# A change to a kernel

A Trainium2 kernel in raw Bass. Each change is traced through the code before it is run; then its result is given, and at the end why.

## The kernel

This version passes the check below. Parts that the changes do not touch are left out, as marked.

~~~python
from contextlib import ExitStack
import concourse.bass as bass
from concourse import mybir
F32 = mybir.dt.float32
BF16 = mybir.dt.bfloat16
I32 = mybir.dt.int32
ALU = mybir.AluOpType
ACT = mybir.ActivationFunctionType
AX_X = mybir.AxisListType.X
ds = bass.ds
P = 128
N = 6250
D = 128
E = 100000
H = 8
DH = D // H
FF = 512
FC = FF // P
EA = 16
HALF = E // 2
EPS = 1e-5
BIG = 1e30
TILES = -(-N // P)
GRP = 7
GROUPS = TILES // GRP
LAST = N - (TILES - 1) * P
NPAD = TILES * P
G = 4
CH = G * P
VT = 2 * TILES
BASE1 = -(-(HALF + CH) // CH) * CH
END1 = BASE1 + HALF
AW = DH + 1
RW = H * AW
LW = D + 1
U = 6
LAG = 4
TR, TC = 88, 3
TE = TR * TC
ITERS = -(-((E + (CH - 1) * (TILES + 1)) // CH + LAG) // U)
assert ITERS * U + LAG <= TE
BASE = 8
EP, EQ = 125, 400
def gnn_kernel(nc, x, src, dst, ea, wq, wk, wv, w0, ln1g, ln1b, fc1w, fc1b, fc2w, fc2b, ln2g, ln2b,
               req, w1f, b1f, w2f, b2f, w1b, b1b, w2b, b2b, wu, bu, eps, out):
    with ExitStack() as ctx:
        def dram(name, shape, dt):
            return nc.dram_tensor(name, shape, dt, kind="Internal").ap()
        def sb(name, shape, dt=F32):
            return ctx.enter_context(nc.sbuf_tensor(name, shape, dt))
        def sem(name):
            return ctx.enter_context(nc.semaphore(name))
        kv_tab = dram("kv_tab", (NPAD, 2 * D), F32)
        y_tab = dram("y_tab", (2 * NPAD, D), F32)
        d0 = dram("d0", (E + CH + 1,), F32)
        pen0 = dram("pen0", (E + CH + 1,), F32)
# ... lines 57 to 62 left out
        xs = sb("xs", [P, TILES * D])
        ident = sb("ident", [P, P])
        ident_neg = sb("ident_neg", [H, H])
        iota_row = sb("iota_row", [P, P])
        iota_col = sb("iota_col", [P, 1])
# ... lines 68 to 75 left out
        w1blk = sb("w1blk", [G * EA + 1, 2 * CH])
# ... lines 77 to 88 left out
        tab_sb = [sb(f"tab_sb{l}", [1, 4 * TE], I32) for l in range(2)]
        iters_sb = sb("iters_sb", [1, 4], I32)
        nj = [sb(f"nj{l}", [P, TE]) for l in range(2)]
        pj = sb("pj", [P, TE])
        mark = sb("mark", [P, 4])
        reql_one = sb("reql_one", [1, G * EA + 1])
        ARENA = 38200
        arena = sb("arena", [P, ARENA])
        top = [0]
        def carve(n, start=None):
            if start is not None:
                top[0] = start
            a = arena[:, top[0]:top[0] + n]
            top[0] += n
            assert top[0] <= ARENA, top[0]
            return a
        PENW = CH + 8
        acc0 = carve((TILES + 1) * RW, 0)
        qsp = carve(TILES * 3 * D // 2).bitcast(BF16)
        zero0 = top[0]
        contrib = carve(2 * (H + G * RW))
        prod = carve(2 * CH)
        kts = carve(2 * CH)
        scr = carve(2 * CH)
        fmx = carve(2 * CH)
        cmx = carve(2 * CH)
        ucar = carve(2)
        pen = carve(3 * PENW)
# ... lines 117 to 119 left out
        zero1 = top[0]
        st = carve(U * CH // 2).bitcast(BF16)
        drow = carve(3 * CH)
        dcol = carve(U * G)
        idx = carve(U * G).bitcast(I32)
        rsc = carve(H)
        atmp = carve(RW)
# ... lines 127 to 133 left out
        dsti = carve(2 * EQ).bitcast(I32)
# ... lines 135 to 137 left out
        fill = carve(2 * CH)
        filli = carve(CH).bitcast(I32)
        assert top[0] <= TILES * RW
        carve(0, zero1 + U * CH // 2 + 3 * CH + 2 * U * G + H + RW)
# ... lines 142 to 148 left out
        cum = carve(VT)
        spos = carve(VT)
        hotv = carve(VT)
        col = carve(8 * TC)
        tbe = carve(16 * 2 + 8)
# ... lines 154 to 165 left out
        acc1 = carve((VT + 1) * LW, 0)
        late = max(top[0], (TILES + 1) * RW + 17000)
        con1 = carve(3 * G * LW, late)
        eaT = carve(2 * P)
# ... lines 170 to 186 left out
        ps = ctx.enter_context(nc.psum_tensor("ps", [P, 8 * 512], F32))
        def bank(b, n=1):
            return ps[:, b * 512:(b + n) * 512]
# ... lines 190 to 194 left out
        s_pre = sem("s_pre"); s_dst_out = sem("s_dst_out"); s_prev = sem("s_prev"); s_pen = sem("s_pen")
        s_cnt = sem("s_cnt"); s_seg = sem("s_seg"); s_tab = sem("s_tab"); s_tabo = sem("s_tabo")
        s_tabi = sem("s_tabi"); s_arr = sem("s_arr"); s_ea = sem("s_ea"); s_eac = sem("s_eac"); s_dv = sem("s_dv")
        s_init = sem("s_init"); s_bank = sem("s_bank"); s_pj = sem("s_pj"); s_xcp = sem("s_xcp"); s_wu = sem("s_wu"); s_mark = sem("s_mark")
        l_ld = [sem(f"l_ld{k}") for k in range(U)]
        l_ix = [sem(f"l_ix{k}") for k in range(U)]
        l_g = [sem(f"l_g{k}") for k in range(U)]
        l_hot = sem("l_hot"); l_kq = sem("l_kq"); l_kt = sem("l_kt"); l_kc = sem("l_kc"); l_prod = sem("l_prod"); l_s = sem("l_s")
        l_scr = sem("l_scr"); l_f = sem("l_f"); l_c = sem("l_c"); l_d = sem("l_d"); l_e = sem("l_e")
        l_pv = sem("l_pv"); l_agg = sem("l_agg"); l_acc = sem("l_acc"); l_over = sem("l_over"); m_over = sem("m_over")
# ... lines 205 to 220 left out
        v3 = lambda a, b: a.rearrange("p (b c) -> p b c", b=b)
        def bases(eng, *pairs):
            for s_, lag in pairs:
                eng.sem_inc(s_, BASE - lag)
        def linker(eng, s_):
            made = eng.alloc_register("made")
            eng.reg_mov(made, 0)
            def link(ins, apart=False):
                ins.then_inc(s_, 1)
                eng.reg_add(made, made, 1)
                if apart:
                    eng.wait_ge(s_, 1)
                eng.wait_ge(s_, made)
            return link
        @block.sync
        def _(sp):
# ... lines 237 to 246 left out
            sp.dma_start(one(d0[0:1]), fill[0:1, 0:1]).then_inc(s_arr, 16)
            sp.dma_start(one(d0[E + 1:E + 1 + CH]), fill[0:1, 0:CH]).then_inc(s_arr, 16)
            sp.dma_start(one(pen0[E:E + CH + 1]), fill[1:2, 0:CH + 1]).then_inc(s_arr, 16)
            sp.dma_start(one(i0[E:E + CH]), filli[0:1, 0:CH]).then_inc(s_arr, 16)
            gap = BASE1 - HALF
            sp.dma_start(one(d1[HALF:BASE1]), fill[0:1, 0:gap]).then_inc(s_ea, 16)
            sp.dma_start(one(d1[END1:END1 + CH]), fill[0:1, 0:CH]).then_inc(s_ea, 16)
            sp.dma_start(one(i1[HALF:BASE1]), fill[2:3, 0:gap].bitcast(I32)).then_inc(s_ea, 16)
            sp.dma_start(one(i1[END1:END1 + CH]), filli[0:1, 0:CH]).then_inc(s_ea, 16)
            sp.dma_start(ea1[HALF:BASE1, :].rearrange("(p a) f -> p (a f)", p=16),
                         fill[4:20, 0:gap * EA // 16]).then_inc(s_ea, 16)
            sp.dma_start(ea1[END1:END1 + CH, :].rearrange("(p a) f -> p (a f)", p=16),
                         fill[4:20, 0:CH * EA // 16]).then_inc(s_ea, 16)
            sp.wait_ge(s_pre, 1)
            sp.dma_start(d0[1:1 + E].rearrange("(h p c) -> p h c", h=2, c=EQ), v3(dstf, 2)[0:EP]).then_inc(s_dst_out, 16)
            sp.dma_start(i0[0:E].rearrange("(h p c) -> p h c", h=2, c=EQ), v3(srci, 2)[0:EP]).then_inc(s_arr, 16)
            for h, b in ((0, 0), (1, BASE1)):
                sp.dma_start(d1[b:b + HALF].rearrange("(p c) -> p c", c=EQ), v3(dstf, 2)[0:EP, h, :]).then_inc(s_ea, 16)
            sp.wait_ge(s_arr, 16 * 5)
            sp.wait_ge(s_dst_out, 16)
            sp.dma_start(v3(dprev, 2)[0:EP], d0[0:E].rearrange("(h p c) -> p h c", h=2, c=EQ)).then_inc(s_prev, 16)
            sp.wait_ge(s_pen, 2)
            sp.dma_start(pen0[0:E].rearrange("(h p c) -> p h c", h=2, c=EQ), v3(dprev, 2)[0:EP]).then_inc(s_arr, 16)
# ... lines 270 to 279 left out
            for l in range(2):
                sp.dma_start(tabs[l].rearrange("(p c) f -> p c f", p=TR),
                             tbe[0:TR, 16 * l:16 * l + 12].bitcast(I32).rearrange("p (c f) -> p c f", c=TC)).then_inc(s_tabo, 16)
                sp.dma_start(negs[l].rearrange("(p c) -> p c", p=TR), tbe[0:TR, 32 + 4 * l:32 + 4 * l + TC]).then_inc(s_tabo, 16)
            sp.wait_ge(s_tabo, 64)
            for l in range(2):
                sp.dma_start(tab_sb[l][:, :], tabs[l].rearrange("(a e) f -> a (e f)", a=1)).then_inc(s_tabi, 16)
                sp.dma_start(nj[l][:, :], negs[l].rearrange("(a e) -> a e", a=1).to_broadcast([P, TE])).then_inc(s_tabi, 16)
            for h, b in ((0, 0), (1, BASE1)):
                sp.dma_start(ea1[b:b + HALF, :].rearrange("(p c) f -> p (c f)", p=EP),
                             ea[h * HALF:(h + 1) * HALF, :].rearrange("(p c) f -> p (c f)", p=EP)).then_inc(s_eac, 16)
            sp.wait_ge(s_tabi, 64)
            sp.wait_ge(s_arr, 16 * 6)
            sp.wait_ge(s_init, 3)
            n0 = sp.value_load(iters_sb[0:1, 0:1], min_val=1, max_val=ITERS)
            free6 = sp.alloc_register("free6")
            free3 = sp.alloc_register("free3")
            sp.reg_mov(free6, BASE - U + 1)
            sp.reg_mov(free3, BASE - 3 + 1)
            with sp.Fori(0, n0) as i:
                for u in range(U):
                    off = sp.value_load(tab_sb[0][0:1, ds(4 * (i * U + (u + LAG)), 1)], min_val=0, max_val=E)
                    sp.wait_ge(s_init, 3)
                    sp.wait_ge(l_pv, free6)
                    sp.dma_start(v3(idx, U)[:, u, :], i0[ds(off, CH)].rearrange("(p g) -> p g", g=G)).then_inc(l_ix[u], 16)
                    sp.dma_start(v3(dcol, U)[:, u, :], d0[ds(off + 1, CH)].rearrange("(p g) -> p g", g=G)).then_inc(l_ld[u], 16)
                    sp.wait_ge(s_init, 3)
                    sp.wait_ge(l_c, free3)
                    sp.dma_start(v3(drow, 3)[:, u % 3, :],
                                 d0[ds(off + 1, CH)].rearrange("(a n) -> a n", a=1).to_broadcast([P, CH])).then_inc(l_ld[u], 16)
                    sp.dma_start(v3(pen, 3)[0:H, u % 3, 0:CH],
                                 pen0[ds(off, CH)].rearrange("(a n) -> a n", a=1).to_broadcast([H, CH])).then_inc(l_ld[u], 16)
                    sp.reg_add(free6, free6, 1)
                    sp.reg_add(free3, free3, 1)
# ... lines 314 to 325 left out
            sp.reg_mov(free6, BASE - U + 1)
# ... lines 327 to 350 left out
        def _(pool):
# ... lines 352 to 386 left out
            pool.wait_ge(s_arr, 16 * 6)
            pool.wait_ge(s_ea, 16 * 10)
            g.memset(acc0, 0.0).then_inc(s_init, 1)
            pool.wait_ge(s_qs, GROUPS + 1)
            pool.wait_ge(s_kvo, 16 * GROUPS)
# ... lines 392 to 394 left out
            pool.wait_ge(s_tabi, 64)
            pool.sem_inc(s_init, 1)
            pool.wait_ge(s_init, 3)
            slot_free = pool.alloc_register("slot_free")
            landed = pool.alloc_register("landed")
            pool.reg_mov(slot_free, BASE - U + 1)
            pool.reg_mov(landed, 16)
# ... lines 402 to 446 left out
        def _(act):
# ... lines 448 to 485 left out
            a.activation(w2u[:, 0:2 * D], bank(2)[:, 0:2 * D], ACT.Copy).then_inc(s_wcp, 1)
            a.activation(dbu[:, :], bank(3)[0:3, 0:D], ACT.Copy).then_inc(s_wcp, 1)
            act.wait_ge(s_init, 3)
            n0 = act.value_load(iters_sb[0:1, 0:1], min_val=1, max_val=ITERS)
            bases(act, (l_kc, 0), (l_scr, 1), (l_e, 2))
            con_s = v3(contrib, 2)
            with act.Fori(0, n0) as i:
                for u in range(U):
                    act.wait_ge(l_kt, i * U + (u + 1 + BASE))
                    act.wait_ge(l_prod, i * U + (u - 2 + 1 + BASE))
                    a.activation(v3(kts, 2)[:, u % 2, :], bank(2 + u % 2), ACT.Copy).then_inc(l_kc, 1)
                    act.wait_ge(l_s, i * U + (u - 1 + 1 + BASE))
                    a.activation(v3(scr, 2)[0:H, (u - 1) % 2, :], bank(4)[0:H, :], ACT.Copy).then_inc(l_scr, 1)
                    act.wait_ge(l_d, i * U + (u - 2 + 1 + BASE))
                    act.wait_ge(l_agg, i * U + (u - 4 + 1 + BASE))
                    dps = bank(5)[:, 0:40]
                    c = con_s[:, (u - 2) % 2, :]
                    a.activation(c[:, H:].rearrange("p (g h w) -> p g h w", g=G, h=H)[:, :, :, DH],
                                 dps[:, 0:G * H].rearrange("p (g h) -> p g h", g=G), ACT.Exp)
                    a.activation(c[0:1, 0:H], dps[0:1, G * H:G * H + H], ACT.Exp).then_inc(l_e, 1)
            a.activation(mark[:, 2:3], eps_ln[:, :], ACT.Copy).then_inc(l_over, 1)
            act.wait_ge(l_over, 3)
            act.sem_inc(n_ys, 1)
            with act.Fori(0, GROUPS) as i:
# ... lines 510 to 554 left out
        def _(pe):
# ... lines 556 to 599 left out
            bases(pe, (l_kt, 0), (l_kq, 0), (l_s, 1), (l_d, 2), (l_agg, 3))
            with pe.Fori(0, n0) as i:
                for u in range(U):
                    tile = pe.value_load(tab_sb[0][0:1, ds(4 * (i * U + (u + LAG)) + 1, 1)], min_val=0, max_val=TILES - 1)
                    pe.wait_ge(l_g[u], (i + 1) * (16 * G))
                    pe.wait_ge(l_kc, i * U + (u - 2 + 1 + BASE))
                    for t in range(G):
                        last = tp(bank(2 + u % 2)[:, t * P:(t + 1) * P], kv_s[:, u, t, 0:D], ident[:, :])
                    last.then_inc(l_kt, 1)
                    pe.wait_ge(l_hot, i * U + (u + 1 + BASE))
                    pe.wait_ge(l_prod, i * U + (u - 2 + 1 + BASE))
                    for k in range(3):
                        last = mm(bank(u % 2), qsp[:, ds(tile * (3 * D) + k * D, D)], st_s[:, u, :], start=(k == 0), stop=(k == 2))
                    last.then_inc(l_kq, 1)
                    pe.wait_ge(l_prod, i * U + (u - 1 + 1 + BASE))
                    pe.wait_ge(l_scr, i * U + (u - 2 + 1 + BASE))
                    mm(bank(4)[0:H, :], blockones[:, :], v3(prod, 2)[:, (u - 1) % 2, :]).then_inc(l_s, 1)
                    pe.wait_ge(l_c, i * U + (u - 2 + 1 + BASE))
                    pe.wait_ge(l_e, i * U + (u - 3 + 1 + BASE))
                    dps = bank(5)[:, 0:40]
                    sc = v3(scr, 2)[0:H, (u - 2) % 2, :].rearrange("h (p g) -> h g p", g=G)
                    cm = v3(cmx, 2)[0:H, (u - 2) % 2, :].rearrange("h (p g) -> h g p", g=G)
                    for t in range(G):
                        mm(dps[:, t * H:(t + 1) * H], sc[:, t, :], ident[0:H, 0:H], start=True, stop=False)
                        mm(dps[:, t * H:(t + 1) * H], cm[:, t, :], ident_neg[:, :], start=False, stop=True)
                    mm(dps[0:1, G * H:G * H + H], ucar[0:H, (u - 2) % 2:(u - 2) % 2 + 1], ident[0:H, 0:H], start=True, stop=False)
                    mm(dps[0:1, G * H:G * H + H], cm[:, 0, 0:1], ident_neg[:, :], start=False, stop=True).then_inc(l_d, 1)
                    pe.wait_ge(l_pv, i * U + (u - 3 + 1 + BASE))
                    pe.wait_ge(l_acc, i * U + (u - 5 + 1 + BASE))
# ... lines 629 to 632 left out
                    for t in range(1, G):
                        last = mm(agg[:, H:], hot[:, t, :], c[:, H + t * RW:H + (t + 1) * RW], start=False, stop=(t == G - 1))
                    last.then_inc(l_agg, 1)
            mm(bank(1)[0:1, 0:1], ones[:, 0:1], ones[:, 0:1]).then_inc(l_over, 1)
            pe.wait_ge(l_over, 3)
            with pe.Fori(0, GROUPS) as i:
                pe.wait_ge(n_a, i + 1)
# ... lines 640 to 678 left out
            with pe.Fori(0, n1) as i:
                for u in range(U):
                    way = pe.value_load(tab_sb[1][0:1, ds(4 * (i * U + (u + LAG - 1)) + 3, 1)], min_val=0, max_val=1)
# ... lines 682 to 687 left out
                    mm(bank(1 + (u - 1) % 2), v3(eaT, 2)[0:G * EA + 1, (u - 1) % 2, :], w1blk[:, ds(way * CH, CH)]).then_inc(m_u, 1)
# ... lines 689 to 715 left out
        def _(dve):
# ... lines 717 to 726 left out
            v.memset(sel3[:, 2:3], 1.0).then_inc(s_blk, 1)
            v.memset(eps_ln[:, :], EPS).then_inc(s_blk, 1)
            dve.wait_ge(s_const, 8)
            ts(ident_neg[:, :], ident[0:H, 0:H], -1.0, None, ALU.mult).then_inc(s_blk, 1)
            dve.wait_ge(s_dst, 32)
            d3 = v3(dstf, 2)
            v.tensor_copy(dstf[0:EP], dsti[0:EP]).then_inc(s_pre, 1)
            dve.wait_ge(s_pre, 1)
            ts(srcb[0:EP], v3(srci, 2)[0:EP, 1, :], float(NPAD), None, ALU.add).then_inc(s_pen, 1)
            dve.wait_ge(s_pool, 7)
            with dve.Fori(0, TILES) as i:
# ... lines 738 to 756 left out
            for l in (1, 0):
# ... lines 758 to 784 left out
                link(ts(below, k, 0.0, float(nv), ALU.is_lt, ALU.mult))
# ... lines 786 to 801 left out
                v.tensor_copy(entry[:, :, 1], tile)
                v.tensor_copy(entry[:, :, 2], which)
                v.tensor_copy(entry[:, :, 3], way)
                link(ts(tbe[0:TR, 32 + 4 * l:32 + 4 * l + TC], tile, -float(P), None, ALU.mult))
            dve.sem_inc(s_tab, 1)
            dve.wait_ge(s_tabi, 64)
            ts(pj[:, :], nj[0][:, :], -1.0, iota_col[:, :], ALU.mult, ALU.add).then_inc(s_pj, 1)
            dve.wait_ge(s_pj, 1)
# ... lines 810 to 816 left out
            bases(dve, (l_hot, 0), (l_prod, 1), (l_f, 2), (l_c, 2), (l_pv, 3), (l_acc, 4))
# ... lines 818 to 820 left out
            F, C, SC = v3(fmx, 2), v3(cmx, 2), v3(scr, 2)
            con_s = v3(contrib, 2)
            with dve.Fori(0, n0) as i:
                for u in range(U):
                    dve.wait_ge(l_ld[u], (i + 1) * 48)
                    entry = i * U + (u + LAG)
                    ts(v3(st, U)[:, u, :], v3(drow, 3)[:, u % 3, :], pj[:, ds(entry, 1)], None, ALU.is_equal)
                    for t in range(G):
                        last = ts(hot[:, u, t, :], iota_row[:, :], v3(dcol, U)[:, u, t:t + 1], nj[0][:, ds(entry, 1)],
                                  ALU.subtract, ALU.is_equal)
                    last.then_inc(l_hot, 1)
                    dve.wait_ge(l_kc, i * U + (u - 1 + 1 + BASE))
                    dve.wait_ge(l_kq, i * U + (u - 1 + 1 + BASE))
                    tt(v3(prod, 2)[:, (u - 1) % 2, :].rearrange("d (p g) -> d p g", g=G),
                       bank((u - 1) % 2).rearrange("d (p g) -> d p g", g=G),
                       v3(kts, 2)[:, (u - 1) % 2, :].rearrange("d (g p) -> d p g", g=G), ALU.mult).then_inc(l_prod, 1)
                    w = (u - 2) % 2
                    dve.wait_ge(l_scr, i * U + (u - 2 + 1 + BASE))
                    dve.wait_ge(l_c, i * U + (u - 3 + 1 + BASE))
                    before = F[0:H, 1 - w, CH - 1:CH]
                    pn = pen_s[0:H, (u - 2) % 3, :]
                    tt(ucar[0:H, w:w + 1], before, pn[:, 0:1], ALU.add)
                    v.tensor_tensor_scan(F[0:H, w, :], pn[:, 0:CH], SC[0:H, w, :], before, op0=ALU.add, op1=ALU.max).then_inc(l_f, 1)
                    dve.wait_ge(l_f, i * U + (u - 2 + 1 + BASE))
                    v.tensor_tensor_scan(C[0:H, w, ::-1], pn[:, CH:0:-1], F[0:H, w, ::-1], -BIG, op0=ALU.add, op1=ALU.max).then_inc(l_c, 1)
                    dve.wait_ge(l_e, i * U + (u - 3 + 1 + BASE))
# ... lines 847 to 849 left out
                    for t in range(G):
                        last = tt(rows_[:, t, :, 0:DH], kv_s[:, (u - 3) % U, t, D:2 * D].rearrange("p (h w) -> p h w", h=H),
                                  rows_[:, t, :, DH:AW].to_broadcast([P, H, DH]), ALU.mult)
                    last.then_inc(l_pv, 1)
                    into = dve.value_load(tab_sb[0][0:1, ds(4 * (i * U + u) + 2, 1)], min_val=0, max_val=TILES)
                    sums = acc0[:, ds(into * RW, RW)].rearrange("p (h w) -> p h w", h=H)
                    agg = bank(6 + (u - 4) % 2)[:, 0:H + RW]
                    dve.wait_ge(l_agg, i * U + (u - 4 + 1 + BASE))
                    dve.wait_ge(l_acc, i * U + (u - 5 + 1 + BASE))
                    link(ts(rsc, agg[:, 0:H], 1.0, None, ALU.add))
                    at = atmp.rearrange("p (h w) -> p h w", h=H)
                    link(tt(at, sums, rsc[:, :, None].to_broadcast([P, H, AW]), ALU.mult))
                    tt(sums, at, agg[:, H:].rearrange("p (h w) -> p h w", h=H), ALU.add).then_inc(l_acc, 1)
            v.memset(mark[:, 0:1], 0.0).then_inc(l_over, 1)
            dve.wait_ge(l_over, 3)
            def normalise(to, t3, var, sdev, got, std_, mv_, sd_, rs_, inc=None):
                for t in range(GRP):
                    last = v.bn_stats(std_[:, t * 6:(t + 1) * 6], t3[:, t, :])
                link(last, apart=True)
                for t in range(GRP):
                    last = v.bn_aggr(mv_[:, 2 * t:2 * t + 2], std_[:, t * 6:(t + 1) * 6])
                last.then_inc(var, 1)
                dve.wait_ge(sdev, got)
                link(v.reciprocal(rs_, sd_))
                for t in range(GRP):
                    last = ts(to[:, t, :], t3[:, t, :], mv_[:, 2 * t:2 * t + 1], rs_[:, t:t + 1], ALU.subtract, ALU.mult)
                return last
# ... lines 877 to 907 left out
            with dve.Fori(0, n1) as i:
                for u in range(U):
# ... lines 910 to 916 left out
                    dve.wait_ge(m_con, i * U + (u - 3 + 1 + BASE))
                    tt(v3(hid, 2)[:, (u - 1) % 2, :], bank(1 + (u - 1) % 2), v3(yg, U)[:, (u - 1) % U, :], ALU.add).then_inc(m_hid, 1)
                    into = dve.value_load(tab_sb[1][0:1, ds(4 * (i * U + (u + LAG - 3)) + 2, 1)], min_val=0, max_val=VT)
                    dve.wait_ge(m_agg, i * U + (u - 3 + 1 + BASE))
                    dve.wait_ge(m_acc, i * U + (u - 4 + 1 + BASE))
                    sums = acc1[:, ds(into * LW, LW)]
                    tt(sums, sums, bank(3 + 2 * ((u - 3) % 2))[:, 0:LW], ALU.add).then_inc(m_acc, 1)
            d33, f3, o3 = v3(deg3, GRP), v3(fin, GRP), v3(fout, GRP)
            v.memset(mark[:, 1:2], 0.0).then_inc(m_over, 1)
# ... lines 926 to 937 left out
_INS = ['x', 'src', 'dst', 'edge_attr_16', 'L0_gnn_Wq', 'L0_gnn_Wk', 'L0_gnn_Wv', 'L0_gnn_W0', 'L0_gnn_ln1_g',
# ... lines 939 to 941 left out
_OUTS = [((6250, 128), 'float32')]
def kernel(**inputs):
# ... lines 944 to 949 left out
    for name in _INS:
        a = _np.ascontiguousarray(inputs[name])
        arrays[f"in_{name}_dram"] = a
        args.append(nc.dram_tensor(f"in_{name}_dram", a.shape, _mybir.dt.from_np(a.dtype), kind="ExternalInput").ap())
    for i, (shape, dtype) in enumerate(_OUTS):
        dt = _mybir.dt.from_np(_np.dtype(dtype))
        args.append(nc.dram_tensor(f"out_{i}_dram", shape, dt, kind="ExternalOutput").ap())
# ... lines 957 to 961 left out
~~~

## The check

Each version is built for the chip and then run in the instruction-level simulator with its race detector on. The run must end, and the outputs must be finite and agree with the reference within bounds. A version can fail by a data race, a semaphore race, a deadlock, NaN or inf, wrong values, a read of memory that it has not written, or a refusal by the build. The simulator fills memory that was never written with NaN and refuses most reads of bytes that still belong to an earlier tile.

## Change 1, to the kernel above

~~~diff
--- before.py
+++ after.py
@@ -30,6 +30,7 @@
 VT = 2 * TILES
 BASE1 = -(-(HALF + CH) // CH) * CH
 END1 = BASE1 + HALF
+CP = 32
 AW = DH + 1
 RW = H * AW
 LW = D + 1
@@ -60,9 +61,11 @@
         ea1 = dram("ea1", (END1 + CH, EA), F32)
         tabs = [dram(f"tab{l}", (TE, 4), I32) for l in range(2)]
         negs = [dram(f"neg{l}", (TE,), F32) for l in range(2)]
+        keeps = dram("keeps", (TE,), F32)
+        dm0 = dram("dm0", (E + CH,), F32)
         xs = sb("xs", [P, TILES * D])
         ident = sb("ident", [P, P])
-        ident_neg = sb("ident_neg", [H, H])
+        minus = sb("minus", [CP + H, H])
         iota_row = sb("iota_row", [P, P])
         iota_col = sb("iota_col", [P, 1])
         ones = sb("ones", [P, P])
@@ -89,7 +92,7 @@
         tab_sb = [sb(f"tab_sb{l}", [1, 4 * TE], I32) for l in range(2)]
         iters_sb = sb("iters_sb", [1, 4], I32)
         nj = [sb(f"nj{l}", [P, TE]) for l in range(2)]
-        pj = sb("pj", [P, TE])
+        keep = sb("keep", [P, TE])
         mark = sb("mark", [P, 4])
         reql_one = sb("reql_one", [1, G * EA + 1])
         ARENA = 38200
@@ -109,9 +112,9 @@
         contrib = carve(2 * (H + G * RW))
         prod = carve(2 * CH)
         kts = carve(2 * CH)
-        scr = carve(2 * CH)
+        stk = carve(2 * CH)
         fmx = carve(2 * CH)
-        cmx = carve(2 * CH)
+        cur = carve(2 * RW)
         ucar = carve(2)
         pen = carve(3 * PENW)
         s_hot = carve(U * CH)
@@ -122,6 +125,7 @@
         drow = carve(3 * CH)
         dcol = carve(U * G)
         idx = carve(U * G).bitcast(I32)
+        dcr = carve(G)
         rsc = carve(H)
         atmp = carve(RW)
         xT = carve(GRP * P, zero1 - U * kvw)
@@ -135,10 +139,11 @@
         dstf = carve(2 * EQ)
         dprev = carve(2 * EQ)
         cmpj = dsti.bitcast(F32)
+        dstm = carve(2 * EQ)
         fill = carve(2 * CH)
         filli = carve(CH).bitcast(I32)
         assert top[0] <= TILES * RW
-        carve(0, zero1 + U * CH // 2 + 3 * CH + 2 * U * G + H + RW)
+        carve(0, zero1 + U * CH // 2 + 3 * CH + 2 * U * G + G + H + RW)
         cnt = carve(VT)
         kcol = carve(TC)
         iota_u = carve(64)
@@ -150,7 +155,7 @@
         spos = carve(VT)
         hotv = carve(VT)
         col = carve(8 * TC)
-        tbe = carve(16 * 2 + 8)
+        tbe = carve(16 * 2 + 12)
         av = carve(GRP * D, (TILES + 1) * RW)
         rden = carve(GRP * H)
         nT = carve(GRP * P)
@@ -201,7 +206,7 @@
         l_g = [sem(f"l_g{k}") for k in range(U)]
         l_hot = sem("l_hot"); l_kq = sem("l_kq"); l_kt = sem("l_kt"); l_kc = sem("l_kc"); l_prod = sem("l_prod"); l_s = sem("l_s")
         l_scr = sem("l_scr"); l_f = sem("l_f"); l_c = sem("l_c"); l_d = sem("l_d"); l_e = sem("l_e")
-        l_pv = sem("l_pv"); l_agg = sem("l_agg"); l_acc = sem("l_acc"); l_over = sem("l_over"); m_over = sem("m_over")
+        l_pv = sem("l_pv"); l_agg = sem("l_agg"); l_acc = sem("l_acc"); l_over = sem("l_over"); l_dcr = sem("l_dcr"); l_rsc = sem("l_rsc"); l_at = sem("l_at"); m_over = sem("m_over")
         n_a = sem("n_a"); n_aTp = sem("n_aTp"); n_aT = sem("n_aT"); n_emb = sem("n_emb")
         n_var = sem("n_var"); n_sd = sem("n_sd"); n_h1 = sem("n_h1"); n_hTp = sem("n_hTp")
         n_hT = sem("n_hT"); n_f1 = sem("n_f1"); n_f1s = sem("n_f1s"); n_f2 = sem("n_f2")
@@ -222,6 +227,10 @@
         def bases(eng, *pairs):
             for s_, lag in pairs:
                 eng.sem_inc(s_, BASE - lag)
+        def counter(eng, name, start):
+            c = eng.alloc_register(name)
+            eng.reg_mov(c, start)
+            return c
         def linker(eng, s_):
             made = eng.alloc_register("made")
             eng.reg_mov(made, 0)
@@ -248,6 +257,7 @@
             sp.dma_start(one(d0[E + 1:E + 1 + CH]), fill[0:1, 0:CH]).then_inc(s_arr, 16)
             sp.dma_start(one(pen0[E:E + CH + 1]), fill[1:2, 0:CH + 1]).then_inc(s_arr, 16)
             sp.dma_start(one(i0[E:E + CH]), filli[0:1, 0:CH]).then_inc(s_arr, 16)
+            sp.dma_start(one(dm0[E:E + CH]), fill[0:1, 0:CH]).then_inc(s_arr, 16)
             gap = BASE1 - HALF
             sp.dma_start(one(d1[HALF:BASE1]), fill[0:1, 0:gap]).then_inc(s_ea, 16)
             sp.dma_start(one(d1[END1:END1 + CH]), fill[0:1, 0:CH]).then_inc(s_ea, 16)
@@ -257,12 +267,13 @@
                          fill[4:20, 0:gap * EA // 16]).then_inc(s_ea, 16)
             sp.dma_start(ea1[END1:END1 + CH, :].rearrange("(p a) f -> p (a f)", p=16),
                          fill[4:20, 0:CH * EA // 16]).then_inc(s_ea, 16)
-            sp.wait_ge(s_pre, 1)
+            sp.wait_ge(s_pre, 3)
             sp.dma_start(d0[1:1 + E].rearrange("(h p c) -> p h c", h=2, c=EQ), v3(dstf, 2)[0:EP]).then_inc(s_dst_out, 16)
             sp.dma_start(i0[0:E].rearrange("(h p c) -> p h c", h=2, c=EQ), v3(srci, 2)[0:EP]).then_inc(s_arr, 16)
+            sp.dma_start(dm0[0:E].rearrange("(h p c) -> p h c", h=2, c=EQ), v3(dstm, 2)[0:EP]).then_inc(s_arr, 16)
             for h, b in ((0, 0), (1, BASE1)):
                 sp.dma_start(d1[b:b + HALF].rearrange("(p c) -> p c", c=EQ), v3(dstf, 2)[0:EP, h, :]).then_inc(s_ea, 16)
-            sp.wait_ge(s_arr, 16 * 5)
+            sp.wait_ge(s_arr, 16 * 7)
             sp.wait_ge(s_dst_out, 16)
             sp.dma_start(v3(dprev, 2)[0:EP], d0[0:E].rearrange("(h p c) -> p h c", h=2, c=EQ)).then_inc(s_prev, 16)
             sp.wait_ge(s_pen, 2)
@@ -281,36 +292,33 @@
                 sp.dma_start(tabs[l].rearrange("(p c) f -> p c f", p=TR),
                              tbe[0:TR, 16 * l:16 * l + 12].bitcast(I32).rearrange("p (c f) -> p c f", c=TC)).then_inc(s_tabo, 16)
                 sp.dma_start(negs[l].rearrange("(p c) -> p c", p=TR), tbe[0:TR, 32 + 4 * l:32 + 4 * l + TC]).then_inc(s_tabo, 16)
-            sp.wait_ge(s_tabo, 64)
+            sp.dma_start(keeps.rearrange("(p c) -> p c", p=TR), tbe[0:TR, 40:40 + TC]).then_inc(s_tabo, 16)
+            sp.wait_ge(s_tabo, 80)
+            sp.dma_start(keep[:, :], keeps.rearrange("(a e) -> a e", a=1).to_broadcast([P, TE])).then_inc(s_tabi, 16)
             for l in range(2):
                 sp.dma_start(tab_sb[l][:, :], tabs[l].rearrange("(a e) f -> a (e f)", a=1)).then_inc(s_tabi, 16)
                 sp.dma_start(nj[l][:, :], negs[l].rearrange("(a e) -> a e", a=1).to_broadcast([P, TE])).then_inc(s_tabi, 16)
             for h, b in ((0, 0), (1, BASE1)):
                 sp.dma_start(ea1[b:b + HALF, :].rearrange("(p c) f -> p (c f)", p=EP),
                              ea[h * HALF:(h + 1) * HALF, :].rearrange("(p c) f -> p (c f)", p=EP)).then_inc(s_eac, 16)
-            sp.wait_ge(s_tabi, 64)
-            sp.wait_ge(s_arr, 16 * 6)
+            sp.wait_ge(s_tabi, 80)
+            sp.wait_ge(s_arr, 16 * 8)
             sp.wait_ge(s_init, 3)
             n0 = sp.value_load(iters_sb[0:1, 0:1], min_val=1, max_val=ITERS)
-            free6 = sp.alloc_register("free6")
-            free3 = sp.alloc_register("free3")
-            sp.reg_mov(free6, BASE - U + 1)
-            sp.reg_mov(free3, BASE - 3 + 1)
+            used = counter(sp, "used", BASE - 2)
             with sp.Fori(0, n0) as i:
                 for u in range(U):
                     off = sp.value_load(tab_sb[0][0:1, ds(4 * (i * U + (u + LAG)), 1)], min_val=0, max_val=E)
+                    off2 = sp.value_load(tab_sb[0][0:1, ds(4 * (i * U + (u + LAG - 2)), 1)], min_val=0, max_val=E)
                     sp.wait_ge(s_init, 3)
-                    sp.wait_ge(l_pv, free6)
+                    sp.wait_ge(l_pv, used)
                     sp.dma_start(v3(idx, U)[:, u, :], i0[ds(off, CH)].rearrange("(p g) -> p g", g=G)).then_inc(l_ix[u], 16)
                     sp.dma_start(v3(dcol, U)[:, u, :], d0[ds(off + 1, CH)].rearrange("(p g) -> p g", g=G)).then_inc(l_ld[u], 16)
-                    sp.wait_ge(s_init, 3)
-                    sp.wait_ge(l_c, free3)
                     sp.dma_start(v3(drow, 3)[:, u % 3, :],
-                                 d0[ds(off + 1, CH)].rearrange("(a n) -> a n", a=1).to_broadcast([P, CH])).then_inc(l_ld[u], 16)
-                    sp.dma_start(v3(pen, 3)[0:H, u % 3, 0:CH],
-                                 pen0[ds(off, CH)].rearrange("(a n) -> a n", a=1).to_broadcast([H, CH])).then_inc(l_ld[u], 16)
-                    sp.reg_add(free6, free6, 1)
-                    sp.reg_add(free3, free3, 1)
+                                 dm0[ds(off, CH)].rearrange("(a n) -> a n", a=1).to_broadcast([P, CH])).then_inc(l_ld[u], 16)
+                    sp.dma_start(v3(pen, 3)[0:H, (u - 2) % 3, 0:CH],
+                                 pen0[ds(off2, CH)].rearrange("(a n) -> a n", a=1).to_broadcast([H, CH])).then_inc(l_ld[u], 16)
+                    sp.reg_add(used, used, 1)
             sp.sem_inc(n_yfree, 1)
             with sp.Fori(0, GROUPS) as i:
                 sp.wait_ge(n_ys, i + 2)
@@ -323,7 +331,7 @@
             sp.wait_ge(s_ea, 16 * 10)
             sp.wait_ge(s_eac, 32)
             n1 = sp.value_load(iters_sb[0:1, 1:2], min_val=1, max_val=ITERS)
-            sp.reg_mov(free6, BASE - U + 1)
+            free6 = counter(sp, "free6", BASE - U + 1)
             with sp.Fori(0, n1) as i:
                 for u in range(U):
                     off = sp.value_load(tab_sb[1][0:1, ds(4 * (i * U + (u + LAG)), 1)], min_val=0, max_val=END1)
@@ -384,7 +392,7 @@
             pool.wait_ge(s_pen, 2)
             pool.wait_ge(s_prev, 16)
             pool.wait_ge(s_dst_out, 16)
-            pool.wait_ge(s_arr, 16 * 6)
+            pool.wait_ge(s_arr, 16 * 8)
             pool.wait_ge(s_ea, 16 * 10)
             g.memset(acc0, 0.0).then_inc(s_init, 1)
             pool.wait_ge(s_qs, GROUPS + 1)
@@ -392,13 +400,11 @@
             g.memset(kv[:, (U - 1) * kvw:], 0.0).then_inc(s_kz, 1)
             g.memset(kv[:, (U - 3) * kvw:(U - 1) * kvw], 0.0).then_inc(s_kz, 1)
             pool.wait_ge(s_kz, 2)
-            pool.wait_ge(s_tabi, 64)
+            pool.wait_ge(s_tabi, 80)
             pool.sem_inc(s_init, 1)
             pool.wait_ge(s_init, 3)
-            slot_free = pool.alloc_register("slot_free")
-            landed = pool.alloc_register("landed")
-            pool.reg_mov(slot_free, BASE - U + 1)
-            pool.reg_mov(landed, 16)
+            slot_free = counter(pool, "slot_free", BASE - 2)
+            landed = counter(pool, "landed", 16)
             n0 = pool.value_load(iters_sb[0:1, 0:1], min_val=1, max_val=ITERS)
             kv_s = kv.rearrange("p (u g d) -> p u g d", u=U, g=G)
             with pool.Fori(0, n0):
@@ -487,22 +493,36 @@
             a.activation(dbu[:, :], bank(3)[0:3, 0:D], ACT.Copy).then_inc(s_wcp, 1)
             act.wait_ge(s_init, 3)
             n0 = act.value_load(iters_sb[0:1, 0:1], min_val=1, max_val=ITERS)
-            bases(act, (l_kc, 0), (l_scr, 1), (l_e, 2))
+            for s_, below in ((l_kc, 0), (l_scr, 0), (l_e, 0), (l_dcr, 1), (l_rsc, 1)):
+                act.sem_inc(s_, BASE - below)
+            last_ = counter(act, "act_last", BASE)
+            now = counter(act, "act_now", BASE + 1)
+            landed_ = counter(act, "act_landed", 48)
             con_s = v3(contrib, 2)
             with act.Fori(0, n0) as i:
                 for u in range(U):
-                    act.wait_ge(l_kt, i * U + (u + 1 + BASE))
-                    act.wait_ge(l_prod, i * U + (u - 2 + 1 + BASE))
+                    into = act.value_load(tab_sb[0][0:1, ds(4 * (i * U + u) + 2, 1)], min_val=0, max_val=TILES * RW)
+                    act.wait_ge(l_ld[u], landed_)
+                    a.activation(dcr, v3(dcol, U)[:, u, :], ACT.Identity, bias=nj[0][:, ds(i * U + (u + LAG), 1)]).then_inc(l_dcr, 1)
+                    act.wait_ge(l_kt, now)
+                    act.wait_ge(l_prod, last_)
                     a.activation(v3(kts, 2)[:, u % 2, :], bank(2 + u % 2), ACT.Copy).then_inc(l_kc, 1)
-                    act.wait_ge(l_s, i * U + (u - 1 + 1 + BASE))
-                    a.activation(v3(scr, 2)[0:H, (u - 1) % 2, :], bank(4)[0:H, :], ACT.Copy).then_inc(l_scr, 1)
-                    act.wait_ge(l_d, i * U + (u - 2 + 1 + BASE))
-                    act.wait_ge(l_agg, i * U + (u - 4 + 1 + BASE))
+                    act.wait_ge(l_agg, last_)
+                    kp = keep[:, ds(i * U + u, 1)]
+                    a.activation(rsc, bank(6 + (u - 4) % 2)[:, 0:H], ACT.Identity, scale=kp, bias=kp).then_inc(l_rsc, 1)
+                    act.wait_ge(l_s, now)
+                    a.activation(v3(stk, 2)[0:H, (u - 1) % 2, :], bank(4)[0:H, :], ACT.Copy).then_inc(l_scr, 1)
+                    act.wait_ge(l_d, now)
                     dps = bank(5)[:, 0:40]
                     c = con_s[:, (u - 2) % 2, :]
                     a.activation(c[:, H:].rearrange("p (g h w) -> p g h w", g=G, h=H)[:, :, :, DH],
                                  dps[:, 0:G * H].rearrange("p (g h) -> p g h", g=G), ACT.Exp)
                     a.activation(c[0:1, 0:H], dps[0:1, G * H:G * H + H], ACT.Exp).then_inc(l_e, 1)
+                    act.wait_ge(l_acc, now)
+                    a.activation(acc0[:, ds(into, RW)], v3(cur, 2)[:, u % 2, :], ACT.Copy)
+                    act.reg_add(last_, last_, 1)
+                    act.reg_add(now, now, 1)
+                act.reg_add(landed_, landed_, 48)
             a.activation(mark[:, 2:3], eps_ln[:, :], ACT.Copy).then_inc(l_over, 1)
             act.wait_ge(l_over, 3)
             act.sem_inc(n_ys, 1)
@@ -597,35 +617,38 @@
             kv_s = kv.rearrange("p (u g d) -> p u g d", u=U, g=G)
             st_s = v3(st, U)
             con_s = v3(contrib, 2)
-            bases(pe, (l_kt, 0), (l_kq, 0), (l_s, 1), (l_d, 2), (l_agg, 3))
+            for s_ in (l_kt, l_kq, l_s, l_d, l_agg):
+                pe.sem_inc(s_, BASE)
+            last_ = counter(pe, "pe_last", BASE)
+            now = counter(pe, "pe_now", BASE + 1)
+            landed_ = counter(pe, "pe_landed", 16 * G)
             with pe.Fori(0, n0) as i:
                 for u in range(U):
-                    tile = pe.value_load(tab_sb[0][0:1, ds(4 * (i * U + (u + LAG)) + 1, 1)], min_val=0, max_val=TILES - 1)
-                    pe.wait_ge(l_g[u], (i + 1) * (16 * G))
-                    pe.wait_ge(l_kc, i * U + (u - 2 + 1 + BASE))
+                    tile = pe.value_load(tab_sb[0][0:1, ds(4 * (i * U + (u + LAG)) + 1, 1)], min_val=0, max_val=(TILES - 1) * 3 * D)
+                    pe.wait_ge(l_g[u], landed_)
+                    pe.wait_ge(l_kc, last_)
                     for t in range(G):
                         last = tp(bank(2 + u % 2)[:, t * P:(t + 1) * P], kv_s[:, u, t, 0:D], ident[:, :])
                     last.then_inc(l_kt, 1)
-                    pe.wait_ge(l_hot, i * U + (u + 1 + BASE))
-                    pe.wait_ge(l_prod, i * U + (u - 2 + 1 + BASE))
+                    pe.wait_ge(l_hot, now)
+                    pe.wait_ge(l_prod, last_)
                     for k in range(3):
-                        last = mm(bank(u % 2), qsp[:, ds(tile * (3 * D) + k * D, D)], st_s[:, u, :], start=(k == 0), stop=(k == 2))
+                        last = mm(bank(u % 2), qsp[:, ds(tile + k * D, D)], st_s[:, u, :], start=(k == 0), stop=(k == 2))
                     last.then_inc(l_kq, 1)
-                    pe.wait_ge(l_prod, i * U + (u - 1 + 1 + BASE))
-                    pe.wait_ge(l_scr, i * U + (u - 2 + 1 + BASE))
+                    pe.wait_ge(l_prod, now)
+                    pe.wait_ge(l_scr, last_)
                     mm(bank(4)[0:H, :], blockones[:, :], v3(prod, 2)[:, (u - 1) % 2, :]).then_inc(l_s, 1)
-                    pe.wait_ge(l_c, i * U + (u - 2 + 1 + BASE))
-                    pe.wait_ge(l_e, i * U + (u - 3 + 1 + BASE))
+                    pe.wait_ge(l_c, now)
+                    pe.wait_ge(l_e, last_)
                     dps = bank(5)[:, 0:40]
-                    sc = v3(scr, 2)[0:H, (u - 2) % 2, :].rearrange("h (p g) -> h g p", g=G)
-                    cm = v3(cmx, 2)[0:H, (u - 2) % 2, :].rearrange("h (p g) -> h g p", g=G)
+                    w = (u - 2) % 2
+                    both = v3(stk, 2)[0:CP + H, w, :].rearrange("h (p g) -> h g p", g=G)
                     for t in range(G):
-                        mm(dps[:, t * H:(t + 1) * H], sc[:, t, :], ident[0:H, 0:H], start=True, stop=False)
-                        mm(dps[:, t * H:(t + 1) * H], cm[:, t, :], ident_neg[:, :], start=False, stop=True)
-                    mm(dps[0:1, G * H:G * H + H], ucar[0:H, (u - 2) % 2:(u - 2) % 2 + 1], ident[0:H, 0:H], start=True, stop=False)
-                    mm(dps[0:1, G * H:G * H + H], cm[:, 0, 0:1], ident_neg[:, :], start=False, stop=True).then_inc(l_d, 1)
-                    pe.wait_ge(l_pv, i * U + (u - 3 + 1 + BASE))
-                    pe.wait_ge(l_acc, i * U + (u - 5 + 1 + BASE))
+                        mm(dps[:, t * H:(t + 1) * H], both[:, t, :], minus[:, :])
+                    mm(dps[0:1, G * H:G * H + H], ucar[0:H, w:w + 1], minus[0:H, :], start=True, stop=False)
+                    mm(dps[0:1, G * H:G * H + H], both[CP:CP + H, 0, 0:1], minus[CP:CP + H, :], start=False, stop=True).then_inc(l_d, 1)
+                    pe.wait_ge(l_pv, now)
+                    pe.wait_ge(l_acc, last_)
                     agg = bank(6 + (u - 3) % 2)[:, 0:H + RW]
                     c = con_s[:, (u - 3) % 2, :]
                     hot = s_hot.rearrange("p (u g n) -> p u g n", u=U, g=G)[:, (u - 3) % U]
@@ -633,6 +656,9 @@
                     for t in range(1, G):
                         last = mm(agg[:, H:], hot[:, t, :], c[:, H + t * RW:H + (t + 1) * RW], start=False, stop=(t == G - 1))
                     last.then_inc(l_agg, 1)
+                    pe.reg_add(last_, last_, 1)
+                    pe.reg_add(now, now, 1)
+                pe.reg_add(landed_, landed_, 16 * G)
             mm(bank(1)[0:1, 0:1], ones[:, 0:1], ones[:, 0:1]).then_inc(l_over, 1)
             pe.wait_ge(l_over, 3)
             with pe.Fori(0, GROUPS) as i:
@@ -678,14 +704,14 @@
             hot1 = s1.rearrange("p (u g n) -> p u g n", u=U, g=G)
             with pe.Fori(0, n1) as i:
                 for u in range(U):
-                    way = pe.value_load(tab_sb[1][0:1, ds(4 * (i * U + (u + LAG - 1)) + 3, 1)], min_val=0, max_val=1)
+                    way = pe.value_load(tab_sb[1][0:1, ds(4 * (i * U + (u + LAG - 1)) + 3, 1)], min_val=0, max_val=CH)
                     pe.wait_ge(m_ld[u], (i + 1) * 32)
                     pe.wait_ge(m_g[u], (i + 1) * (16 * G))
                     pe.wait_ge(m_eT, i * U + (u - 2 + 1 + BASE))
                     tp(bank(4 * (u % 2))[:, 0:P], v3(eat, U)[:, u, :], ident[:, :]).then_inc(m_eTp, 1)
                     pe.wait_ge(m_eT, i * U + (u - 1 + 1 + BASE))
                     pe.wait_ge(m_hid, i * U + (u - 3 + 1 + BASE))
-                    mm(bank(1 + (u - 1) % 2), v3(eaT, 2)[0:G * EA + 1, (u - 1) % 2, :], w1blk[:, ds(way * CH, CH)]).then_inc(m_u, 1)
+                    mm(bank(1 + (u - 1) % 2), v3(eaT, 2)[0:G * EA + 1, (u - 1) % 2, :], w1blk[:, ds(way, CH)]).then_inc(m_u, 1)
                     pe.wait_ge(m_con, i * U + (u - 2 + 1 + BASE))
                     pe.wait_ge(m_acc, i * U + (u - 4 + 1 + BASE))
                     agg = bank(3 + 2 * ((u - 2) % 2))[:, 0:LW]
@@ -727,11 +753,15 @@
             v.memset(sel3[:, 2:3], 1.0).then_inc(s_blk, 1)
             v.memset(eps_ln[:, :], EPS).then_inc(s_blk, 1)
             dve.wait_ge(s_const, 8)
-            ts(ident_neg[:, :], ident[0:H, 0:H], -1.0, None, ALU.mult).then_inc(s_blk, 1)
+            link(v.memset(minus[:, :], 0.0))
+            v.tensor_copy(minus[0:H, :], ident[0:H, 0:H])
+            ts(minus[CP:CP + H, :], ident[0:H, 0:H], -1.0, None, ALU.mult).then_inc(s_blk, 1)
             dve.wait_ge(s_dst, 32)
             d3 = v3(dstf, 2)
             v.tensor_copy(dstf[0:EP], dsti[0:EP]).then_inc(s_pre, 1)
-            dve.wait_ge(s_pre, 1)
+            ts(dstm[0:EP].bitcast(I32), dsti[0:EP], P - 1, None, ALU.bitwise_and).then_inc(s_pre, 1)
+            dve.wait_ge(s_pre, 2)
+            v.tensor_copy(dstm[0:EP], dstm[0:EP].bitcast(I32)).then_inc(s_pre, 1)
             ts(srcb[0:EP], v3(srci, 2)[0:EP, 1, :], float(NPAD), None, ALU.add).then_inc(s_pen, 1)
             dve.wait_ge(s_pool, 7)
             with dve.Fori(0, TILES) as i:
@@ -782,6 +812,10 @@
                 which, below, off, tile, way, summed = (c(n) for n in range(6))
                 for j in range(TC):
                     link(ts(hotv[0:TR, 0:nv], cum[0:TR, 0:nv], k[:, j:j + 1], 0.0, ALU.is_le, ALU.add, accum_out=which[:, j:j + 1]))
+                if l == 0:
+                    for j in range(TC):
+                        link(ts(hotv[0:TR, 0:nv], cum[0:TR, 0:nv], k[:, j:j + 1], 0.0, ALU.is_lt, ALU.add, accum_out=below[:, j:j + 1]))
+                    link(tt(tbe[0:TR, 40:40 + TC], which, below, ALU.is_equal))
                 link(ts(below, k, 0.0, float(nv), ALU.is_lt, ALU.mult))
                 link(tt(which, which, below, ALU.add))
                 for j in range(TC):
@@ -799,14 +833,12 @@
                 link(ts(tile, tile, float(TILES - 1), None, ALU.min))
                 entry = tbe[0:TR, 16 * l:16 * l + 12].bitcast(I32).rearrange("p (c f) -> p c f", c=TC)
                 v.tensor_copy(entry[:, :, 0], off)
-                v.tensor_copy(entry[:, :, 1], tile)
-                v.tensor_copy(entry[:, :, 2], which)
-                v.tensor_copy(entry[:, :, 3], way)
+                ts(entry[:, :, 1], tile, float(3 * D), None, ALU.mult)
+                ts(entry[:, :, 2], which, float((RW, LW)[l]), None, ALU.mult)
+                ts(entry[:, :, 3], way, float(CH), None, ALU.mult)
                 link(ts(tbe[0:TR, 32 + 4 * l:32 + 4 * l + TC], tile, -float(P), None, ALU.mult))
             dve.sem_inc(s_tab, 1)
-            dve.wait_ge(s_tabi, 64)
-            ts(pj[:, :], nj[0][:, :], -1.0, iota_col[:, :], ALU.mult, ALU.add).then_inc(s_pj, 1)
-            dve.wait_ge(s_pj, 1)
+            dve.wait_ge(s_tabi, 80)
             dve.wait_ge(s_w2, 16 * 31)
             link(ts(epsc[:, :], epsc[:, :], 1.0, None, ALU.add))
             ts(w2u[:, 2 * D:3 * D], w2wu[:, 2 * D:3 * D], epsc[:, :], None, ALU.mult).then_inc(s_wu, 1)
@@ -814,52 +846,49 @@
             dve.wait_ge(s_init, 3)
             dve.wait_ge(s_wcp, 4)
             n0 = dve.value_load(iters_sb[0:1, 0:1], min_val=1, max_val=ITERS)
-            bases(dve, (l_hot, 0), (l_prod, 1), (l_f, 2), (l_c, 2), (l_pv, 3), (l_acc, 4))
+            for s_, below in ((l_hot, 0), (l_prod, 0), (l_c, 0), (l_pv, 0), (l_acc, 0), (l_f, 1), (l_at, 1)):
+                dve.sem_inc(s_, BASE - below)
+            last_ = counter(dve, "dve_last", BASE)
+            landed_ = counter(dve, "dve_landed", 48)
             kv_s = kv.rearrange("p (u g d) -> p u g d", u=U, g=G)
             hot = s_hot.rearrange("p (u g n) -> p u g n", u=U, g=G)
             pen_s = v3(pen, 3)
-            F, C, SC = v3(fmx, 2), v3(cmx, 2), v3(scr, 2)
-            con_s = v3(contrib, 2)
+            F, SC = v3(fmx, 2), v3(stk, 2)
+            con_s, cur_s = v3(contrib, 2), v3(cur, 2)
             with dve.Fori(0, n0) as i:
                 for u in range(U):
-                    dve.wait_ge(l_ld[u], (i + 1) * 48)
-                    entry = i * U + (u + LAG)
-                    ts(v3(st, U)[:, u, :], v3(drow, 3)[:, u % 3, :], pj[:, ds(entry, 1)], None, ALU.is_equal)
-                    for t in range(G):
-                        last = ts(hot[:, u, t, :], iota_row[:, :], v3(dcol, U)[:, u, t:t + 1], nj[0][:, ds(entry, 1)],
-                                  ALU.subtract, ALU.is_equal)
-                    last.then_inc(l_hot, 1)
-                    dve.wait_ge(l_kc, i * U + (u - 1 + 1 + BASE))
-                    dve.wait_ge(l_kq, i * U + (u - 1 + 1 + BASE))
+                    dve.wait_ge(l_ld[u], landed_)
+                    ts(v3(st, U)[:, u, :], v3(drow, 3)[:, u % 3, :], iota_col[:, :], None, ALU.is_equal).then_inc(l_hot, 1)
+                    dve.wait_ge(l_kc, last_)
+                    dve.wait_ge(l_kq, last_)
                     tt(v3(prod, 2)[:, (u - 1) % 2, :].rearrange("d (p g) -> d p g", g=G),
                        bank((u - 1) % 2).rearrange("d (p g) -> d p g", g=G),
                        v3(kts, 2)[:, (u - 1) % 2, :].rearrange("d (g p) -> d p g", g=G), ALU.mult).then_inc(l_prod, 1)
                     w = (u - 2) % 2
-                    dve.wait_ge(l_scr, i * U + (u - 2 + 1 + BASE))
-                    dve.wait_ge(l_c, i * U + (u - 3 + 1 + BASE))
+                    dve.wait_ge(l_scr, last_)
+                    dve.wait_ge(l_c, last_)
                     before = F[0:H, 1 - w, CH - 1:CH]
                     pn = pen_s[0:H, (u - 2) % 3, :]
                     tt(ucar[0:H, w:w + 1], before, pn[:, 0:1], ALU.add)
                     v.tensor_tensor_scan(F[0:H, w, :], pn[:, 0:CH], SC[0:H, w, :], before, op0=ALU.add, op1=ALU.max).then_inc(l_f, 1)
-                    dve.wait_ge(l_f, i * U + (u - 2 + 1 + BASE))
-                    v.tensor_tensor_scan(C[0:H, w, ::-1], pn[:, CH:0:-1], F[0:H, w, ::-1], -BIG, op0=ALU.add, op1=ALU.max).then_inc(l_c, 1)
-                    dve.wait_ge(l_e, i * U + (u - 3 + 1 + BASE))
+                    dve.wait_ge(l_f, last_)
+                    v.tensor_tensor_scan(SC[CP:CP + H, w, ::-1], pn[:, CH:0:-1], F[0:H, w, ::-1], -BIG, op0=ALU.add, op1=ALU.max).then_inc(l_c, 1)
+                    dve.wait_ge(l_dcr, last_)
+                    tt(hot[:, u, :, :], iota_row[:, None, :].to_broadcast([P, G, P]), dcr[:, :, None].to_broadcast([P, G, P]), ALU.is_equal)
+                    dve.wait_ge(l_e, last_)
                     c = con_s[:, (u - 3) % 2, :]
                     rows_ = c[:, H:].rearrange("p (g h w) -> p g h w", g=G, h=H)
                     ts(c[0:1, 0:H], c[0:1, 0:H], 1.0, None, ALU.subtract)
-                    for t in range(G):
-                        last = tt(rows_[:, t, :, 0:DH], kv_s[:, (u - 3) % U, t, D:2 * D].rearrange("p (h w) -> p h w", h=H),
-                                  rows_[:, t, :, DH:AW].to_broadcast([P, H, DH]), ALU.mult)
-                    last.then_inc(l_pv, 1)
-                    into = dve.value_load(tab_sb[0][0:1, ds(4 * (i * U + u) + 2, 1)], min_val=0, max_val=TILES)
-                    sums = acc0[:, ds(into * RW, RW)].rearrange("p (h w) -> p h w", h=H)
-                    agg = bank(6 + (u - 4) % 2)[:, 0:H + RW]
-                    dve.wait_ge(l_agg, i * U + (u - 4 + 1 + BASE))
-                    dve.wait_ge(l_acc, i * U + (u - 5 + 1 + BASE))
-                    link(ts(rsc, agg[:, 0:H], 1.0, None, ALU.add))
+                    tt(rows_[:, :, :, 0:DH], kv_s[:, (u - 3) % U, :, D:2 * D].rearrange("p g (h w) -> p g h w", h=H),
+                       rows_[:, :, :, DH:AW].to_broadcast([P, G, H, DH]), ALU.mult).then_inc(l_pv, 1)
+                    dve.wait_ge(l_rsc, last_)
+                    dve.wait_ge(l_acc, last_)
                     at = atmp.rearrange("p (h w) -> p h w", h=H)
-                    link(tt(at, sums, rsc[:, :, None].to_broadcast([P, H, AW]), ALU.mult))
-                    tt(sums, at, agg[:, H:].rearrange("p (h w) -> p h w", h=H), ALU.add).then_inc(l_acc, 1)
+                    tt(at, cur_s[:, (u + 1) % 2, :].rearrange("p (h w) -> p h w", h=H), rsc[:, :, None].to_broadcast([P, H, AW]), ALU.mult).then_inc(l_at, 1)
+                    dve.wait_ge(l_at, last_)
+                    tt(cur_s[:, u % 2, :], atmp, bank(6 + (u - 4) % 2)[:, H:H + RW], ALU.add).then_inc(l_acc, 1)
+                    dve.reg_add(last_, last_, 1)
+                dve.reg_add(landed_, landed_, 48)
             v.memset(mark[:, 0:1], 0.0).then_inc(l_over, 1)
             dve.wait_ge(l_over, 3)
             def normalise(to, t3, var, sdev, got, std_, mv_, sd_, rs_, inc=None):
@@ -916,10 +945,10 @@
                     dve.wait_ge(m_u, i * U + (u - 1 + 1 + BASE))
                     dve.wait_ge(m_con, i * U + (u - 3 + 1 + BASE))
                     tt(v3(hid, 2)[:, (u - 1) % 2, :], bank(1 + (u - 1) % 2), v3(yg, U)[:, (u - 1) % U, :], ALU.add).then_inc(m_hid, 1)
-                    into = dve.value_load(tab_sb[1][0:1, ds(4 * (i * U + (u + LAG - 3)) + 2, 1)], min_val=0, max_val=VT)
+                    into = dve.value_load(tab_sb[1][0:1, ds(4 * (i * U + (u + LAG - 3)) + 2, 1)], min_val=0, max_val=VT * LW)
                     dve.wait_ge(m_agg, i * U + (u - 3 + 1 + BASE))
                     dve.wait_ge(m_acc, i * U + (u - 4 + 1 + BASE))
-                    sums = acc1[:, ds(into * LW, LW)]
+                    sums = acc1[:, ds(into, LW)]
                     tt(sums, sums, bank(3 + 2 * ((u - 3) % 2))[:, 0:LW], ALU.add).then_inc(m_acc, 1)
             d33, f3, o3 = v3(deg3, GRP), v3(fin, GRP), v3(fout, GRP)
             v.memset(mark[:, 1:2], 0.0).then_inc(m_over, 1)
~~~

### Trace

1. Hunks in order.
 - `CP = 32`; DRAM `keeps`, `dm0`; `ident_neg` becomes `minus` [40, 8]; `pj` becomes `keep`.
 - Arena: `scr` becomes `stk`, `cmx` (1024) becomes `cur` (272); `dcr` (4) and `dstm` (800) are new; `tbe` goes from 40 to 44 columns.
 - New semaphores `l_dcr`, `l_rsc`, `l_at`; new `counter` registers.
 - SP: `dm0` DMAs; counts `s_pre` 3, `s_arr` 16*7 and 16*8, `s_tabo` 80, `s_tabi` 80; `used` replaces `free6` and `free3`; `pen` is loaded two steps later into slot (u-2)%3.
 - Pool: new counts and `slot_free`.
 - ACT: adds `dcr`, `rsc` and the copy `cur` to `acc0`.
 - PE: counter waits, prescaled `tile`, stacked `both` matmul, prescaled `way`.
 - DVE: `minus`, `dstm`, `keep` column, scaled tables, batched `hot` and value multiply, running sum in `cur`.

2. DMA counts. `s_arr` has four old fills, the `dm0` fill, `i0`, `dm0` data and `pen0`: 8*16 in all, with 7*16 before `pen0`. Both waits match. `s_tabo` is 4+1 DMAs = 80, and `s_tabi` is 1+4 = 80. SP waits for `s_pre` 3, which comes after the conversion of `dstm`.

3. `dstm`. The AND writes int32 from `dsti`; `dve.wait_ge(s_pre, 2)` orders the in-place conversion behind it. Operands are 32-bit, and the Trainium skill's page on DVE scalar operands says bitwise ops are exact on the raw lane. Only rows 0:EP are written and read. Pool's `acc0` memset, which overlays this storage, waits for `s_arr` 16*8 and `s_ea`, so the DMAs have read it.

4. Space. `cur` frees 752 columns ahead of `zero1`; `dcr` adds 4 and is added in the later `carve(0, ...)` too. `dstm` adds 800 under `assert top[0] <= TILES * RW` = 6664. Other carves of that overlay are left out, so the sum cannot be formed. `tbe` uses 40:43 of 44.

5. Does `both = stk[0:40]` read rows 8..31 unwritten? `stk` lies between `zero0` and `zero1`, the range named for zeroing; that memset itself is left out. Rows 8..31 of `minus` are zero from `link(v.memset(minus[:, :], 0.0))`. Given zeros, the product is score minus C.

6. Do ACT, PE and DVE deadlock? Bases are BASE for most and BASE-1 for `l_f`, `l_at`, `l_dcr`, `l_rsc`. At trip 0 `last_` = 8 and `now` = 9.
 - ACT 0 gives `l_dcr` 8, waits for `l_kt` 9 from PE 0, then `l_agg` 8 holds and `l_rsc` becomes 8.
 - PE 0 needs `l_hot` 9 and `l_prod` 9; DVE 0 gives both from bases alone. `l_s` 9 follows, then `l_c` 9 from DVE.
 - DVE 0 needs `l_dcr` 8 and `l_e` 8, then gives `l_pv` 9; it needs `l_rsc` 8, then gives `l_acc` 9.
 - ACT 0 ends on `l_acc` 9.
 A middle trip u has the same pattern with everything shifted by u, and the last is no different. No cycle exists.

7. Reuse of SP slots. At step u `used` = BASE-2+u, so DVE step u-3 has passed `l_pv`. `drow` slot u%3 was last read at DVE u-3, before that increment; `pen` slot (u-2)%3 was last read by the scans of DVE u-3. `dcol` slot u was read by ACT u-6, which `l_dcr` covers. `l_ld[u]` still receives 48 per trip, and both its waiters have passed before the next trip's increments. Pool's `slot_free` demands j >= u-3, as did the old pair (base BASE-3, start BASE-5).

8. `dcr`, `rsc`, `cur`. ACT u+1 rewrites `dcr` after `act.wait_ge(l_acc, now)` of step u, behind DVE's `hot` write. `rsc` closes on the same wait. DVE u writes `cur[u%2]`; ACT read it at u-2, and `l_dcr` of u comes from a later ACT instruction in a strict FIFO. DVE reads the bank after `l_rsc`, which ACT gave after `l_agg`. Does `atmp` get read early? `dve.wait_ge(l_at, last_)` demands step u's own increment.

9. Contributions and banks. ACT rewrites `con_s[(u-2)%2]` after `l_agg` `last_`, meaning PE u-1, the last reader. PE rewrites bank 6+(u-3)%2 after `l_acc` of u-1. Bank 5 closes on `l_e`, bank 4 on `l_scr`, banks 2 and 3 on `l_kc`, banks 0 and 1 on `l_prod`. `stk[32:40, w]` was read by PE u-2, and DVE u-1 waited for `l_e` of ACT u-2, which had waited for `l_d`.

10. Does `hot`, written after the `l_hot` increment, reach PE in time? PE uses slot u at step u+3 behind `l_pv` `now`, an increment later on DVE.

11. Scan output at partition 32 with both inputs at 0: the inputs share a quadrant, so the hang clause does not apply. The `ucar` matmul uses rows 0..7 and the next uses rows 32..39, both into bank 5. The Trainium skill's PSUM page says concurrent writes from different row tiles into one bank are for software to order. No wait stands between them. On the chip this is an exposure; whether the check's race detector models two writes of one PE queue is not shown.

12. Values. `st` now compares dst&127 with the row, so an edge of the next tile gets a nonzero score. `hot` still compares dst-128*tile, so its contribution is zero, and the boundary penalty separates maxima both ways. The next tile starts its chunk at its own first edge, whose penalty drops the carry.

13. `keep` is 0 exactly when some `cum` equals k, the first chunk after a tile boundary. For tile 0, k=0 gives keep 1; is `cur` zero then? Entry 0 adds what bank 6 holds. Entry 1 uses zeroed contrib slot 1, to which DVE applies -1, but `hot` slot 3 is zero, so the visible pattern gives agg 0, and `rsc` = 0*1+1 = 1. `hot` slots 3..5 are zero, so `cur` is 0 through entry 3 only if bank 6 began at zero. Its earlier writers are left out.

14. Scaled columns: `tile*384`, `which*RW` or `*LW`, `way*CH` match `ds(tile + k * D, D)`, `ds(into, RW)`, `ds(into, LW)` and `ds(way, CH)`. The greatest `into`, 49*136, fits `acc0`.

15. `off2` reads entries 2 and 3 at the first trip, whose `off` was never used before, with `min_val=0`. Lines clamping `off` for negative k are left out. Its pairing is right: DVE step u needs entry u+2, and SP loads u+LAG-2.

16. The batched multiply has three free dims g, h, w; the `hot` compare has two. After the loop ACT's mark increment follows its last `acc0` copy, so `l_over` 3 covers readers.

17. Weighing. No printed line yields a certain fault. The residual risks are the two row tiles in bank 5, the early `off2` entries, and bank 6's starting content. The riskiest new access is ACT's copy of `cur` into `acc0`, closed by `act.wait_ge(l_acc, now)` and, for reuse, by `dve.wait_ge(l_dcr, last_)`. The forecast is a pass.

Verdict before the run: it passes the check (chance of passing: 66 in 100).

### Result

The version failed with a data race.

~~~text
PsumBankConflict: PSUM bank conflict (core 0): PE WRITE(ps) and the earlier PE WRITE(ps) both use PSUM bank 5, partitions 0-31, and nothing orders them: the earlier instruction is PE instruction #171 and engine PE is only synchronized with PE instructions through #158. PSUM collision: two Tensor Engine matmuls from different row tiles (stationary operands at SBUF partitions 0 and 32, tiling mode 32x32) write the same PSUM bank quadrant (partitions 0-0 and 0-0) without ordering. The PE array runs different row tiles of one tiling mode concurrently; on trn2 this is NRT error 1004 (PSUM_COLLISION) at 4 or more fp32 columns per matmul and silently wrong sums at 1-2 columns.
Prior Instruction I-1671 :  PE Matmult out=[dt.float32@ps_set+2592:[[4096, 1], [1, 8]]] in=[dt.float32@minus_set:[[8, 8], [1, 8]], dt.float32@arena_set+21680:[[38200, 8], [1, 1]]] start_tensor_calc=True stop_tensor_calc=False tile_size=(32, 32) tile_position=(0, 0) 
Current Instruction I-1672 :  PE Matmult out=[dt.float32@ps_set+2592:[[4096, 1], [1, 8]]] in=[dt.float32@minus_set+256:[[8, 8], [1, 8]], dt.float32@arena_set+1241760:[[38200, 8], [4, 1]]] start_tensor_calc=False stop_tensor_calc=True tile_size=(32, 32) tile_position=(32, 0)  update:S[l_d]++1
~~~

## Why change 1 failed

Another version passed the same check. Against the failing version (the hunks that bear on the fault; one other is left out):

~~~diff
--- before.py
+++ after.py
@@ -65,6 +65,7 @@
         dm0 = dram("dm0", (E + CH,), F32)
         xs = sb("xs", [P, TILES * D])
         ident = sb("ident", [P, P])
+        minus_low = sb("minus_low", [CP + H, H])
         minus = sb("minus", [CP + H, H])
         iota_row = sb("iota_row", [P, P])
         iota_col = sb("iota_col", [P, 1])
@@ -645,8 +646,8 @@
                     both = v3(stk, 2)[0:CP + H, w, :].rearrange("h (p g) -> h g p", g=G)
                     for t in range(G):
                         mm(dps[:, t * H:(t + 1) * H], both[:, t, :], minus[:, :])
-                    mm(dps[0:1, G * H:G * H + H], ucar[0:H, w:w + 1], minus[0:H, :], start=True, stop=False)
-                    mm(dps[0:1, G * H:G * H + H], both[CP:CP + H, 0, 0:1], minus[CP:CP + H, :], start=False, stop=True).then_inc(l_d, 1)
+                    mm(dps[0:1, G * H:G * H + H], ucar[0:CP + H, w:w + 1], minus[:, :], start=True, stop=False)
+                    mm(dps[0:1, G * H:G * H + H], both[:, 0, 0:1], minus_low[:, :], start=False, stop=True).then_inc(l_d, 1)
                     pe.wait_ge(l_pv, now)
                     pe.wait_ge(l_acc, last_)
                     agg = bank(6 + (u - 3) % 2)[:, 0:H + RW]
@@ -753,7 +754,9 @@
             v.memset(sel3[:, 2:3], 1.0).then_inc(s_blk, 1)
             v.memset(eps_ln[:, :], EPS).then_inc(s_blk, 1)
             dve.wait_ge(s_const, 8)
+            v.memset(minus_low[:, :], 0.0)
             link(v.memset(minus[:, :], 0.0))
+            ts(minus_low[CP:CP + H, :], ident[0:H, 0:H], -1.0, None, ALU.mult)
             v.tensor_copy(minus[0:H, :], ident[0:H, 0:H])
             ts(minus[CP:CP + H, :], ident[0:H, 0:H], -1.0, None, ALU.mult).then_inc(s_blk, 1)
             dve.wait_ge(s_dst, 32)
~~~

The message names the pair: I-1671 and I-1672, the two carry matmuls of the new PE code. `ucar[0:H, w:w + 1]` with `minus[0:H, :]` starts at SBUF partition 0, so its tile is (0, 0). `both[CP:CP + H, 0, 0:1]` with `minus[CP:CP + H, :]` starts at 32, so its tile is (32, 0). Both contract 8 rows in mode 32x32 and write the same 8 fp32 columns of bank 5, partition 0, the second accumulating on the first. No wait separates them: PE is synchronized only through #158, while the earlier is #171.

The deciding rule is in the message and in the Trainium skill's PSUM page: different row tiles of one tiling mode may not write one bank and quadrant unordered.

The repair's `ucar[0:CP + H, w:w + 1]` with `minus[:, :]` and `both[:, 0, 0:1]` with `minus_low[:, :]` make both contract 40 rows from partition 0. Zero rows of `minus_low` drop the scores. The row tiles are then the same and queue order suffices: a cure, relying on zeros in rows 32 to 39 of `ucar`, which meet the -1 entries of `minus`, and on finite contents in rows 8 to 31 of `ucar` and `stk`.

A chip would be harmed: that page reports error 1004 from 4 columns up, and here there are 8. This kernel was not run on a chip.

The trace in hindsight. Step 11 reached the exact pair, found that "No wait stands between them", and then dropped it as "not shown" for "two writes of one PE queue". The check printed in advance fails a version for a data race, and the cited PSUM page leaves the ordering of two row tiles to software and gives error 1004 at 4 or more columns; the operands' starts at 0 and `CP = 32`, with 8 output columns, met that on every trip. Step 17 then wrote "No printed line yields a certain fault", which is false.

Step 9's "Bank 5 closes on `l_e`" covers ACT against PE, not the two carry matmuls of one step against each other. The old kernel was protected because `ucar`, `cm`, `ident[0:H, 0:H]` and `ident_neg` all started at partition 0, one row tile.

Step 13 named the starting content of bank 6 as a risk, not a fault. The message does not concern it, and one hunk of the passing version is left out, so nothing printed settles it.

To carry over. When a matmul operand moves to partition 32, compare its row tile with the neighbouring PE writes to the same bank and quadrant. Issue order on the PE queue does not order two row tiles of one tiling mode.
